# Start-up section: gate masks get a deeper ring, gate sums are split around the Toeplitz convolution, and the related stores, waits and matmul order move

A Trainium2 kernel in raw Bass, reviewed for correctness before it was run.

## The reference

~~~python
import numpy as np
import jax
import jax.numpy as jnp
def _softmax(x, axis=-1):
    return jax.nn.softmax(x, axis=axis)
def _gelu(x):
    return jax.nn.gelu(x, approximate=True)
def _silu(x):
    return jax.nn.silu(x)
def _sigmoid(x):
    return jax.nn.sigmoid(x)
def _layernorm(x, axis=-1, eps=1e-05):
    m = jnp.mean(x, axis=axis, keepdims=True)
    v = jnp.var(x, axis=axis, keepdims=True)
    return (x - m) / jnp.sqrt(v + eps)
def _scatter_add(tgt, idx, src, axis=0):
    return tgt.at[idx].add(src)
def _segment_sum(src, seg, n):
    return jax.ops.segment_sum(src, seg, n)
kernel_name = 'mk_decoder_postln_d1_seqx_r8_6a2b5c'
def setup_inputs(seed: int=0):
    np.random.seed(seed)
    _w = jnp.asarray
    def _rec_inputs():
        import jax
        import jax.numpy as jnp
        _rk = jax.random.key(seed)
        x = -0.0005207 + 1.001 * jax.random.normal(jax.random.fold_in(_rk, 1), (32, 64, 128), jnp.float32)
        _lenS = 64 - jax.random.randint(jax.random.fold_in(_rk, 7), (32,), 0, max(1, 64 // 4) + 1, jnp.int32)
        _lenS2 = 64 - jax.random.randint(jax.random.fold_in(_rk, 8), (32,), 0, max(1, 64 // 4) + 1, jnp.int32)
        _ctx_512P = jax.random.normal(jax.random.fold_in(_rk, 11), (32, 16, 64), jnp.float32)
        _ctx_512c = jax.random.dirichlet(jax.random.fold_in(_rk, 511), 0.3 * jnp.ones((16,), jnp.float32), (32, 64))
        _ctx_512t = jnp.einsum('bsk,bkd->bsd', _ctx_512c, _ctx_512P)
        _ctx_512t = _ctx_512t * jax.lax.rsqrt(jnp.mean(jnp.square(_ctx_512t)) + 1e-12) * 0.953939
        ctx_512 = 0.502058 + 0.29099 * (_ctx_512t + 0.3 * jax.random.normal(jax.random.fold_in(_rk, 611), (32, 64, 64), jnp.float32))
        itok_BxS2xS_0_7 = jax.random.randint(jax.random.fold_in(_rk, 12), (32, 64, 64), 0, 8, jnp.int32)
        return (x, ctx_512, itok_BxS2xS_0_7)
    x, ctx_512, itok_BxS2xS_0_7 = _rec_inputs()
    def _L0_attn_setup():
        import jax, jax.numpy as jnp
        import numpy as np
        B, L, H, N = (8, 512, 128, 32)
        def _s4d_kernel(log_dt, A_real, A_imag, C_real, C_imag, seq_len):
            dt = jnp.exp(log_dt)[:, None]
            A = -jnp.exp(A_real) + 1j * A_imag
            dtA = A * dt
            C = (C_real + 1j * C_imag) * (jnp.exp(dtA) - 1.0) / A
            vand = jnp.exp(dtA[:, :, None] * jnp.arange(seq_len, dtype=jnp.float32))
            return 2.0 * jnp.einsum('hn,hnl->hl', C, vand).real
        key = jax.random.key(seed)
        k0, k1, k2, k3 = jax.random.split(key, 4)
        u = jax.random.normal(k0, (B, L, H), jnp.float32)
        log_dt = jnp.log(0.001) + jax.random.uniform(k1, (H,), jnp.float32) * (jnp.log(0.1) - jnp.log(0.001))
        A_real = jnp.full((H, N), jnp.log(0.5), jnp.float32)
        A_imag = jnp.broadcast_to(jnp.pi * jnp.arange(N, dtype=jnp.float32), (H, N))
        C_real = jax.random.normal(k2, (H, N), jnp.float32) * 0.5 ** 0.5
        C_imag = jax.random.normal(k3, (H, N), jnp.float32) * 0.5 ** 0.5
        D = jnp.asarray(0.0, jnp.float32)
        return dict(u=u, log_dt=log_dt, A_real=A_real, A_imag=A_imag, C_real=C_real, C_imag=C_imag, D=D)
    _L0_attn_all = _L0_attn_setup()
    _L0_attn_in = {k: v for k, v in _L0_attn_all.items() if k in ('log_dt', 'A_real', 'A_imag', 'C_real', 'C_imag', 'D')}
    del _L0_attn_all
    def _L0_xattn_setup():
        import jax, jax.numpy as jnp
        import numpy as np
        key = jax.random.key(seed)
        k1, k2, k3, k4, k5 = jax.random.split(key, 5)
        B, K, S, E, I, D = (4, 2, 64, 8, 128, 256)
        x = jax.random.normal(k1, (B, S, I), dtype=jnp.float32)
        weights = jax.random.uniform(k2, (B, K, S), dtype=jnp.float32)
        ensembles = jax.random.randint(k3, (B, K, S), 0, E, dtype=jnp.int64)
        lim1 = float(np.sqrt(6.0 / (D + I)))
        proj_in = jax.random.uniform(k4, (E, D, I), dtype=jnp.float32, minval=-lim1, maxval=lim1)
        proj_out = jax.random.uniform(k5, (E, I, D), dtype=jnp.float32, minval=-lim1, maxval=lim1)
        return {'x': x, 'weights': weights, 'ensembles': ensembles, 'proj_in': proj_in, 'proj_out': proj_out}
    _L0_xattn_all = _L0_xattn_setup()
    _L0_xattn_in = {k: v for k, v in _L0_xattn_all.items() if k in ('proj_in', 'proj_out')}
    del _L0_xattn_all
    def _L0_ffn_setup():
        import jax, jax.numpy as jnp
        import numpy as np
        B, S, D_MODEL, D_FF = (4, 256, 128, 512)
        def _quantum_transform(hidden, theta, w_real, w_imag):
            imag = w_imag * jnp.sin(theta + hidden * 0.1)
            quantum_phase = jnp.cos(theta) * w_real + jnp.sin(theta) * w_imag
            return hidden + quantum_phase * imag * 0.1
        key = jax.random.key(seed)
        ks = jax.random.split(key, 8)
        return {'x': jax.random.normal(ks[0], (B, S, D_MODEL), dtype=jnp.float32), 'W1': jax.random.normal(ks[1], (D_MODEL, D_FF), dtype=jnp.float32) * (1.0 / np.sqrt(D_MODEL)), 'b1': jnp.zeros((D_FF,), dtype=jnp.float32), 'quantum_phases': jax.random.normal(ks[2], (D_FF,), dtype=jnp.float32) * (2.0 * np.pi), 'quantum_weights_real': jax.random.normal(ks[3], (D_FF,), dtype=jnp.float32) * 0.1, 'quantum_weights_imag': jax.random.normal(ks[4], (D_FF,), dtype=jnp.float32) * 0.1, 'W2': jax.random.normal(ks[5], (D_FF, D_MODEL), dtype=jnp.float32) * (1.0 / np.sqrt(D_FF)), 'b2': jnp.zeros((D_MODEL,), dtype=jnp.float32)}
    _L0_ffn_all = _L0_ffn_setup()
    _L0_ffn_in = {k: v for k, v in _L0_ffn_all.items() if k in ('W1', 'b1', 'quantum_phases', 'quantum_weights_real', 'quantum_weights_imag', 'W2', 'b2')}
    del _L0_ffn_all
    return {'x': x, 'ctx_512': ctx_512, 'itok_BxS2xS_0_7': itok_BxS2xS_0_7, 'L0_attn_log_dt': _L0_attn_in['log_dt'], 'L0_attn_A_real': _L0_attn_in['A_real'], 'L0_attn_A_imag': _L0_attn_in['A_imag'], 'L0_attn_C_real': _L0_attn_in['C_real'], 'L0_attn_C_imag': _L0_attn_in['C_imag'], 'L0_attn_D': _L0_attn_in['D'], 'L0_xattn_proj_in': _L0_xattn_in['proj_in'], 'L0_xattn_proj_out': _L0_xattn_in['proj_out'], 'L0_ffn_W1': _L0_ffn_in['W1'], 'L0_ffn_b1': _L0_ffn_in['b1'], 'L0_ffn_quantum_phases': _L0_ffn_in['quantum_phases'], 'L0_ffn_quantum_weights_real': _L0_ffn_in['quantum_weights_real'], 'L0_ffn_quantum_weights_imag': _L0_ffn_in['quantum_weights_imag'], 'L0_ffn_W2': _L0_ffn_in['W2'], 'L0_ffn_b2': _L0_ffn_in['b2']}
def reference(x, ctx_512, itok_BxS2xS_0_7, L0_attn_log_dt, L0_attn_A_real, L0_attn_A_imag, L0_attn_C_real, L0_attn_C_imag, L0_attn_D, L0_xattn_proj_in, L0_xattn_proj_out, L0_ffn_W1, L0_ffn_b1, L0_ffn_quantum_phases, L0_ffn_quantum_weights_real, L0_ffn_quantum_weights_imag, L0_ffn_W2, L0_ffn_b2):
    import jax
    import jax.numpy as jnp
    def _L0_attn_ref(u, log_dt, A_real, A_imag, C_real, C_imag, D):
        import jax, jax.numpy as jnp
        import numpy as np
        B, L, H, N = (8, 512, 128, 32)
        def _s4d_kernel(log_dt, A_real, A_imag, C_real, C_imag, seq_len):
            dt = jnp.exp(log_dt)[:, None]
            A = -jnp.exp(A_real) + 1j * A_imag
            dtA = A * dt
            C = (C_real + 1j * C_imag) * (jnp.exp(dtA) - 1.0) / A
            vand = jnp.exp(dtA[:, :, None] * jnp.arange(seq_len, dtype=jnp.float32))
            return 2.0 * jnp.einsum('hn,hnl->hl', C, vand).real
        seq_len = u.shape[1]
        K = _s4d_kernel(log_dt, A_real, A_imag, C_real, C_imag, seq_len)
        n_fft = 2 * seq_len
        u_f = jnp.fft.rfft(u, n=n_fft, axis=1)
        k_f = jnp.fft.rfft(K, n=n_fft, axis=-1).T
        y = jnp.fft.irfft(u_f * k_f[None], n=n_fft, axis=1)[:, :seq_len]
        y = y + D * u
        return jax.nn.gelu(y, approximate=False)
    def _L0_xattn_ref(x, weights, ensembles, proj_in, proj_out):
        import jax, jax.numpy as jnp
        import numpy as np
        E = proj_in.shape[0]
        h = jax.nn.relu(jnp.einsum('edi,bsi->bsed', proj_in, x))
        o = jnp.einsum('eid,bsed->bsei', proj_out, h)
        onehot = jax.nn.one_hot(ensembles, E, dtype=x.dtype)
        gate = jnp.einsum('bks,bkse->bse', weights, onehot)
        return jnp.einsum('bsei,bse->bsi', o, gate)
    def _L0_ffn_ref(x, W1, b1, quantum_phases, quantum_weights_real, quantum_weights_imag, W2, b2):
        import jax, jax.numpy as jnp
        import numpy as np
        B, S, D_MODEL, D_FF = (4, 256, 128, 512)
        def _quantum_transform(hidden, theta, w_real, w_imag):
            imag = w_imag * jnp.sin(theta + hidden * 0.1)
            quantum_phase = jnp.cos(theta) * w_real + jnp.sin(theta) * w_imag
            return hidden + quantum_phase * imag * 0.1
        hidden = jnp.einsum('bsd,df->bsf', x, W1) + b1
        q = _quantum_transform(hidden, quantum_phases, quantum_weights_real, quantum_weights_imag)
        act = jax.nn.relu(q)
        return jnp.einsum('bsf,fd->bsd', act, W2) + b2
    x = _layernorm(x + _L0_attn_ref(x, L0_attn_log_dt, L0_attn_A_real, L0_attn_A_imag, L0_attn_C_real, L0_attn_C_imag, L0_attn_D), axis=-1)
    x = _layernorm(x + _L0_xattn_ref(x, ctx_512, itok_BxS2xS_0_7, L0_xattn_proj_in, L0_xattn_proj_out), axis=-1)
    x = _layernorm(x + _L0_ffn_ref(x, L0_ffn_W1, L0_ffn_b1, L0_ffn_quantum_phases, L0_ffn_quantum_weights_real, L0_ffn_quantum_weights_imag, L0_ffn_W2, L0_ffn_b2), axis=-1)
    return x
_drawn_inputs = setup_inputs
def setup_inputs(seed=0):
    import zlib
    import numpy as np
    out = dict(_drawn_inputs(seed))
    spreads = {'L0_attn_A_real': (-0.6931471824645996, 0.6),
     'L0_ffn_b1': (0.0, 0.1),
     'L0_ffn_b2': (0.0, 0.1)}
    factors = {'L0_ffn_quantum_phases': 8.0,
     'L0_ffn_quantum_weights_real': 34.969,
     'L0_ffn_quantum_weights_imag': 8.0}
    for name, (base, spread) in spreads.items():
        noise = np.random.default_rng([zlib.crc32(name.encode()), seed]).standard_normal(out[name].shape)
        drawn = base * np.exp(spread * noise) if base else spread * noise
        out[name] = jnp.asarray(drawn.astype(out[name].dtype))
    for name, factor in factors.items():
        out[name] = (out[name] * factor).astype(out[name].dtype)
    return out
~~~

## The kernel before

This version passed the check below.

Parts that the change does not touch are left out, as marked.

~~~python
from contextlib import ExitStack
import concourse.bass as bass
from concourse import mybir
F32 = mybir.dt.float32
F32R = mybir.dt.float32r
I32 = mybir.dt.int32
ALU = mybir.AluOpType
ACT = mybir.ActivationFunctionType
AX_X = mybir.AxisListType.X
P = 128
TWO_PI_HI = 6.28125
TWO_PI_LO = 0.0019353071795864769
INV_TWO_PI = 0.15915494309189535
ROUND = 12582912.0
PI_BELOW = 3.1415925
TWO_PI_BELOW = 6.283185
EPS = 1e-5
def view(ap, dims, shift=0):
    return bass.AP(ap.tensor, ap.offset + shift, [list(ap.ap[0])] + [list(d) for d in dims])
SLOTS = {
    "y_turn": -16, "z1": -15, "stats1": -14, "var1": -13, "rstd1": -12, "norm1a": -11, "norm1b": -10,
    "xt_turn": -9, "xt_high": -8, "xt_low": -7,
    "o_evac": 19, "o_turn": 20, "z2": 21, "stats2": 22, "var2": 23, "rstd2": 24, "norm2": 25,
    "x2_turn": 27, "x2_high": 28, "x2_low": 29,
    "f_first": 31, "f_turn": 33, "f_hid": 34, "f_frac": 34, "f_sine": 35, "f_mix": 36, "f_high": 38, "f_low": 39,
    "f_second": 41,
    "y_evac": 56, "out_turn": 62, "z3": 63, "stats3": 64, "var3": 65, "rstd3": 66, "norm3": 68,
}
PER_BLOCK = {"f_first", "f_turn", "f_hid", "f_frac", "f_sine", "f_mix", "f_high", "f_low", "f_second"}
F_STEP = (4, 4, 3, 1)
def s4d_moe_ffn_decoder(nc, x, x_rev, gate_w, gate_id, s4d_par, w_in, w_out, w1, w2, ffn_par,
                        kpad, gates, y_dram, out):
    T = x.shape[1]
    L = gate_w.shape[0] // 2
    H = x.shape[0]
    N = (s4d_par.shape[1] - 2) // 4
    B = T // L
    E, F = gates.shape[0], w1.shape[1]
    NB = w_in.shape[1] // P
    DH = NB // E
    GT = 512
    G = T // GT
    TG = GT // P
    BG = GT // L
    FB = F // P
    LAG = 4
    RING = 5
    JC = 4
    HH = H // 2 // JC
    HQ = H // 4
    assert H == P and L == 64 and B == 32 and FB == 4 and NB == 16 and G == 4 and N == 32 and E == 8
    with ExitStack() as ctx:
        def sb(name, shape, dt=F32):
            return ctx.enter_context(nc.sbuf_tensor(name, shape, dt))
        def sem(name):
            return ctx.enter_context(nc.semaphore(name))
        GS = E * GT
        NGB = 3
        gbuf = sb("gbuf", [P, NGB * GS])
        gate_g = [gbuf[:, i * GS:(i + 1) * GS] for i in range(NGB)]
        prod = gate_g[0]
        win_raw, wout_raw = gate_g[1][:, 0:NB * P], gate_g[1][:, NB * P:2 * NB * P]
        ids = gate_g[2][:, 0:1024].bitcast(I32)
        gws = gate_g[2][:, 1024:2048]
        mask = [gate_g[2][:, 2048 + 1024 * i:3072 + 1024 * i] for i in range(2)]
        tbuf = sb("tbuf", [P, H // 2 * L])
        toep = tbuf[:, :].rearrange("p (c v) -> p c v", c=2)
        hid = [tbuf[:, 512 * i:512 * i + 512] for i in range(FB)]
        turn = [tbuf[:, 2048 + 512 * i:2560 + 512 * i] for i in range(FB)]
        xs = sb("xs", [P, T])
        scr = sb("scr", [P, 7168])
        xrev = scr[:, 0:2048]
        gsum = scr[:, 2048:4096]
        y_gelu = scr[:, 4096:6144]
        w1_raw = scr[:, 6144:6656]
        w2_raw = scr[:, 6656:7168]
        gated = [scr[:, 512 * i:512 * i + 512] for i in range(RING)]
        whole = [scr[:, 2560 + 512 * i:3072 + 512 * i] for i in range(2)]
        o_sb = scr[:, 6144:6656]
        y_sb = scr[:, 6656:7168]
        y_t = [scr[:, 4096 + 512 * i:4608 + 512 * i] for i in range(2)]
        fin = [scr[:, 5120:5632], y_t[0]]
        xt_h, xt_l = sb("xt_h", [P, T], F32R), sb("xt_l", [P, T], F32R)
        win_h, win_l = sb("win_h", [P, NB * P], F32R), sb("win_l", [P, NB * P], F32R)
        wout_h, wout_l = sb("wout_h", [P, NB * P], F32R), sb("wout_l", [P, NB * P], F32R)
        w1_h, w1_l = sb("w1_h", [P, F], F32R), sb("w1_l", [P, F], F32R)
        w2_h, w2_l = sb("w2_h", [P, F], F32R), sb("w2_l", [P, F], F32R)
        hb_h, hb_l = sb("hb_h", [P, RING, GT], F32R), sb("hb_l", [P, RING, GT], F32R)
        x2_h, x2_l = sb("x2_h", [P, GT], F32R), sb("x2_l", [P, GT], F32R)
        AR = 3
        act_h, act_l = sb("act_h", [P, AR, GT], F32R), sb("act_l", [P, AR, GT], F32R)
        ones = sb("ones", [P, P])
        ident = sb("ident", [P, P])
        pairs = sb("pairs", [P, 32])
        nhalf = sb("nhalf", [P, TG])
        warm = sb("warm", [P, 1])
        kp = sb("kp", [P, 2 * L])
        kt = sb("kt", [L, P])
        fc = sb("fc", [P, 4 * FB + 1])
        s4 = sb("s4", [P, 4 * N + 2])
        ar, ai, cr, ci = (s4[:, N * i:N * i + N] for i in range(4))
        ldt, dsk = s4[:, 4 * N:4 * N + 1], s4[:, 4 * N + 1:4 * N + 2]
        NA = N + FB
        ang, kturn, rest, sn, sh, cs, tq = (sb(n, [P, NA]) for n in ("ang", "kturn", "rest", "sn", "sh", "cs", "tq"))
        dt_ = sb("dt_", [P, 1])
        ea, dre, mag, zm, are, den, inv, t0, t1, t2, t3 = (
# ... lines 107 to 122 left out
        bank = ctx.enter_context(nc.psum_tensor("bank", [P, 8, 512], F32))
        o_ps, y_ps = bank[:, 0, :], bank[:, 3, :]
        HR = 3
        h_ps = [bank[:, 4 + i, :] for i in range(HR)]
        def f_ps(m):
            return h_ps[m % FB - 2] if m >= FB * G - 2 else bank[:, 1 + m % 2, :]
        t_ps = bank[:, 7, :]
        names = """nhalf kzero kturn kt par ids gws xrev x win wout w1 w2 ffn kpad ystore gstore
            cst exp dre mag rest sin zm zhi inv den pp pq red kp qpow
            whi wlo mask gsum gev conv gelu yturn z1 var1 rstd1 xn1 xt xth xtl
            in gated hi lo out oev ot z2 var2 rstd2 xn2 x2t x2h x2l
            fin turn whole fev frac sine mix ah ahp al fout yev yt z3 var3 rstd3 res dchain pchain stats1 stats2 stats3"""
        S = {n: sem("s_" + n) for n in names.split()}
# ... lines 136 to 148 left out
        def due(stage, t):
            for g in range(G):
                if stage in PER_BLOCK:
                    for f in range(FB):
                        if slot(stage, g, f) == t:
                            return FB * g + f
                elif slot(stage, g) == t and (g > 0 or SLOTS[stage] > 0):
                    return g
            return None
        LAST_SLOT = slot("norm3", G - 1)
        TB = 2 * FB + 1
        TE = G * FB - 2
        turn_read = {"y_turn": S["z1"], "xt_turn": S["xtl"], "o_turn": S["z2"], "x2_turn": S["x2l"],
                     "out_turn": S["z3"]}
        turns = [(stage, g) for t in range(LAST_SLOT + 1) for stage in turn_read
                 if (g := due(stage, t)) is not None]
        block = ctx.enter_context(nc.Block())
        @block.sync
        def _(sp):
            sp.dma_start(s4[:, :], s4d_par).then_inc(S["par"], 16)
            sp.dma_start(fc[:, :], ffn_par).then_inc(S["ffn"], 16)
            sp.wait_ge(S["kzero"], 1)
            sp.dma_start(bass.AP(kpad.tensor, 0, [[2 * L * HQ, 4], [L, HQ], [1, L]]), kp[:, 0:L]) \
                .then_inc(S["kpad"], 16)
            sp.dma_start(ids, gate_id).then_inc(S["ids"], 16)
            sp.dma_start(gws, gate_w).then_inc(S["gws"], 16)
            sp.dma_start(win_raw, w_in).then_inc(S["win"], 16)
            sp.dma_start(wout_raw, w_out).then_inc(S["wout"], 16)
            sp.dma_start(xrev, x_rev).then_inc(S["xrev"], 16)
            sp.dma_start(w1_raw, w1).then_inc(S["w1"], 16)
            sp.dma_start(w2_raw, w2).then_inc(S["w2"], 16)
            sp.dma_start(xs[:, :], x).then_inc(S["x"], 16)
            sp.wait_ge(S["kt"], 1)
            sp.dma_start(bass.AP(kpad.tensor, L * HQ, [[HQ, L], [2 * L * HQ, 4], [1, HQ]]),
                         kt[:, :].rearrange("l (q h) -> l q h", q=4)).then_inc(S["kpad"], 16)
            sp.wait_ge(S["kpad"], 32)
            for c in range(2):
                for r in range(2):
                    sp.dma_start(toep[L * r:L * r + L, c, :],
                                 bass.AP(kpad.tensor, (2 * r + c) * 2 * L * HQ + HQ, [[HQ, L], [1, L * HQ]])) \
                        .then_inc(s_toep[2 * c + r], 16)
            sp.wait_ge(S["gev"], 2)
            for j in range(4):
                sp.dma_start(bass.AP(gates.tensor, j * T, [[T // 2, 2], [4 * T, 2], [1, T // 2]]),
                             gsum[32 * j:32 * j + 2, :].rearrange("q (a t) -> q a t", a=2)).then_inc(S["gstore"], 16)
            for c in range(2):
                sp.wait_ge(S["gelu"], c + 1)
                for j in range(JC):
                    sp.dma_start(bass.AP(y_dram.tensor, (j * 2 * HH + HH // 2 * c) * L,
                                         [[H * L, B], [HH * L, 2], [1, HH // 2 * L]]),
                                 view(y_gelu[32 * j:32 * j + 32, :], [[HH * L, 2], [1, HH // 2 * L]],
                                      HH // 2 * L * c)).then_inc(S["ystore"], 16)
            def load_gates(g, i):
                if g >= NGB:
                    sp.wait_ge(S["gated"], NB * (g - NGB + 1))
                half = E // 2
                sp.dma_start(gate_g[g % NGB][:, i * half * GT:(i + 1) * half * GT]
                             .rearrange("p (e t) -> p e t", e=half),
                             bass.AP(gates.tensor, i * half * T + g * GT, [[0, P], [T, half], [1, GT]])) \
                    .then_inc(s_gate[g][i], 16)
            def load_y(g):
                if g >= 2:
                    sp.wait_ge(S["yturn"], g - 1)
                sp.dma_start(y_t[g % 2].rearrange("h (b l) -> h b l", l=L),
                             bass.AP(y_dram.tensor, g * BG * H * L, [[L, H], [H * L, BG], [1, L]])) \
                    .then_inc(s_yload[g], 16)
            sp.wait_ge(S["ystore"], 16 * 2 * JC)
            load_y(0)
            sp.wait_ge(S["gstore"], 64)
            sp.wait_ge(S["red"], 1)
            load_gates(0, 0)
            load_gates(0, 1)
            load_y(1)
            sp.wait_ge(S["wlo"], 10)
            load_gates(1, 0)
            load_gates(1, 1)
            load_y(2)
            sp.wait_ge(S["gsum"], 16)
            load_gates(2, 0)
            load_gates(2, 1)
            load_y(3)
            load_gates(3, 0)
            load_gates(3, 1)
            for g in range(G):
                sp.wait_ge(S["res"], g + 1)
                sp.dma_start(grp(out, g), fin[g % 2]).then_inc(s_store[g % 2], 16)
            for i in range(2):
                sp.wait_ge(s_store[i], 16 * G // 2)
        @block.gpsimd
        def _(pool):
            chain = [0]
            def link(ins):
                chain[0] += 1
                ins.then_inc(S["pchain"], 1)
                pool.wait_ge(S["pchain"], chain[0])
            tt = nc.gpsimd.tensor_tensor
            nc.gpsimd.memset(nhalf[:, :], -0.5).then_inc(S["nhalf"], 1)
            nc.gpsimd.memset(pairs[:, :], 0.0).then_inc(S["cst"], 1)
            link(nc.gpsimd.memset(ones[:, :], 1.0))
            pool.wait_ge(S["cst"], 1)
            nc.gpsimd.affine_select(out=ident[:, :], in_=ones[:, :], compare_op=ALU.is_equal, fill=0.0,
                                    base=0, pattern=[[-1, P]], channel_multiplier=1).then_inc(S["cst"], 1)
            pool.wait_ge(S["cst"], 2)
            for q in range(2):
                nc.gpsimd.memset(pairs[L * q:L * q + L, q:q + 1], 1.0).then_inc(S["cst"], 1)
                pool.wait_ge(S["cst"], 3 + q)
            pool.wait_ge(S["par"], 16)
            pool.wait_ge(S["exp"], 1)
            nc.gpsimd.tensor_scalar(are[:, :], ea[:, :], -1.0, None, ALU.mult)
            tt(t0[:, :], ea[:, :], ea[:, :], ALU.mult)
            link(tt(t1[:, :], ai, ai, ALU.mult))
            link(tt(den[:, :], t0[:, :], t1[:, :], ALU.add))
            nc.gpsimd.tensor_scalar(den[:, :], den[:, :], 0.5, None, ALU.mult).then_inc(S["den"], 1)
            tt(t0[:, :], cr, are[:, :], ALU.mult)
            tt(t1[:, :], ci, ai, ALU.mult)
            tt(t2[:, :], ci, are[:, :], ALU.mult)
            link(tt(t3[:, :], cr, ai, ALU.mult))
            nri = tp[:, 0:2 * N]
            tt(nri[:, 0:N], t0[:, :], t1[:, :], ALU.add)
# ... lines 268 to 313 left out
                    tt(shift[k][:, :], nmean[k][:, :], rs[k][:, :], ALU.mult).then_inc(s_rstd[k], 1)
                else:
                    tt(rs[k][:, :], ve[k][:, :], nhalf[:, :], ALU.pow).then_inc(s_rstd[k], 1)
            def low(n):
                pool.wait_ge(S["hi"], n + 1)
                if n >= RING:
                    pool.wait_ge(S["out"], n - RING + 1)
                tt(hb_l[:, n % RING, :], gated[n % RING], hb_h[:, n % RING, :].bitcast(F32), ALU.subtract) \
                    .then_inc(S["lo"], 1)
            inv_std(0, 0)
            for t in range(LAST_SLOT + 1):
                for k in range(3):
                    g = due(f"rstd{k + 1}", t)
                    if g is not None:
                        inv_std(k, g)
                if t < NB * G:
                    low(t)
                if (m := due("f_high", t)) is not None and TB <= m < TE:
                    pool.wait_ge(S["mix"], m + 1)
                    pool.wait_ge(S["fout"], m - AR + 1)
                    nc.gpsimd.tensor_scalar(act_h[:, m % AR, :], hid[m % FB], 0.0, None, ALU.max) \
                        .then_inc(S["ahp"], 1)
        @block.scalar
        def _(act):
            av = nc.scalar.activation
            act.wait_ge(S["nhalf"], 1)
            av(warm[:, :], nhalf[:, 0:1], ACT.Exp)
            act.wait_ge(S["par"], 16)
            av(dt_[:, :], ldt, ACT.Exp)
            av(ea[:, :], ar, ACT.Exp).then_inc(S["exp"], 1)
            act.wait_ge(S["dre"], 1)
            av(mag[:, :], dre[:, :], ACT.Exp).then_inc(S["mag"], 1)
            act.wait_ge(S["rest"], 1)
            av(sn[:, :], rest[:, :], ACT.Sin)
            av(sh[:, :], rest[:, :], ACT.Sin, scale=0.5).then_inc(S["sin"], 1)
            for arrived, dst, raw in (("win", win_h, win_raw), ("wout", wout_h, wout_raw), ("w1", w1_h, w1_raw),
                                      ("w2", w2_h, w2_raw)):
                act.wait_ge(S[arrived], 16)
                av(dst[:, :], raw, ACT.Copy).then_inc(S["whi"], 1)
            act.wait_ge(S["kturn"], 1)
            av(kt[:, :], bank[0:L, 0, 0:P], ACT.Copy).then_inc(S["kt"], 1)
            for a in range(2):
                act.wait_ge(S["gsum"], 8 * (a + 1))
                av(gsum[:, 1024 * a:1024 * a + 1024], bank[:, 4 + 2 * a:6 + 2 * a, :].rearrange("p a b -> p (a b)"),
                   ACT.Copy).then_inc(S["gev"], 1)
            for c in range(2):
                act.wait_ge(S["conv"], c + 1)
                av(view(y_gelu, [[2 * GT, 2], [1, GT]], c * GT), bank[:, 2 * c:2 * c + 2, :], ACT.Gelu) \
                    .then_inc(S["gelu"], 1)
            def normalise(buf, k, g, done, tiles=range(TG)):
                act.wait_ge(s_rstd[k], g + 1)
                for c in tiles:
                    last = av(buf[:, c * P:(c + 1) * P], buf[:, c * P:(c + 1) * P], ACT.Identity,
                              bias=shift[k][:, c:c + 1], scale=rs[k][:, c:c + 1])
                last.then_inc(done, 1)
            def xt_high(g):
                act.wait_ge(S["xt"], g + 1)
                av(grp(xt_h, g), t_ps, ACT.Copy).then_inc(S["xth"], 1)
            for tiles in (range(TG // 2), range(TG // 2, TG)):
                normalise(grp(xs, 0), 0, 0, S["xn1"], tiles)
            xt_high(0)
            def high(n):
                act.wait_ge(S["gated"], n + 1)
                if n >= RING:
                    act.wait_ge(S["out"], n - RING + 1)
                av(hb_h[:, n % RING, :], gated[n % RING], ACT.Copy).then_inc(S["hi"], 1)
            def f_turn(m):
                f = m % FB
                act.wait_ge(S["fin"], m + 1)
                if m >= FB:
                    act.wait_ge(S["al"], m - FB + 1)
                av(turn[f], f_ps(m), ACT.Identity, bias=tbias[:, f:f + 1], scale=0.1 * INV_TWO_PI) \
                    .then_inc(S["turn"], 1)
                if m >= TB:
                    return
                act.wait_ge(S["turn"], m + 1)
                if m >= 2:
                    act.wait_ge(S["frac"], m - 1)
                av(whole[m % 2], turn[f], ACT.Copy, bias=ROUND).then_inc(S["whole"], 1)
            def f_hid(m):
                f = m % FB
                av(hid[f], f_ps(m), ACT.Identity, bias=fc[:, 3 * FB + f:3 * FB + f + 1]).then_inc(S["fev"], 1)
            def f_sine(m):
                act.wait_ge(S["frac"], m + 1)
                av(turn[m % FB], turn[m % FB], ACT.Sin, scale=-TWO_PI_BELOW).then_inc(S["sine"], 1)
            def f_high(m):
                act.wait_ge(S["mix"], m + 1)
                if m >= AR:
                    act.wait_ge(S["fout"], m - AR + 1)
                av(act_h[:, m % AR, :], hid[m % FB], ACT.Relu).then_inc(S["ah"], 1)
            for t in range(LAST_SLOT + 1):
# ... lines 405 to 437 left out
        def _(dve):
            chain = [0]
            def link(ins):
                chain[0] += 1
                ins.then_inc(S["dchain"], 1)
                dve.wait_ge(S["dchain"], chain[0])
            tt, ts, stt = nc.vector.tensor_tensor, nc.vector.tensor_scalar, nc.vector.scalar_tensor_tensor
            nc.vector.memset(kp[:, 0:L], 0.0).then_inc(S["kzero"], 1)
            nc.vector.memset(qpow[:, 0:N], 1.0)
# ... lines 447 to 454 left out
            link(ts(kturn[:, :], kturn[:, :], ROUND, None, ALU.subtract))
            link(stt(rest[:, :], kturn[:, :], -TWO_PI_HI, ang[:, :], ALU.mult, ALU.add))
            link(stt(rest[:, :], kturn[:, :], -TWO_PI_LO, rest[:, :], ALU.mult, ALU.add))
            ts(rest[:, :], rest[:, :], PI_BELOW, -PI_BELOW, ALU.min, ALU.max).then_inc(S["rest"], 1)
            dve.wait_ge(S["den"], 1)
# ... lines 460 to 465 left out
            tt(z1[:, 0:N], mag[:, :], cs[:, 0:N], ALU.mult)
            link(stt(z1[:, N:2 * N], mag[:, :], -1.0, sn[:, 0:N], ALU.mult, ALU.mult))
            ts(zm[:, :], z1[:, 0:N], -1.0, None, ALU.add).then_inc(S["zm"], 1)
            def square(dst, src):
                tt(td[:, 0:2 * N], src, src, ALU.mult)
                link(stt(dst[:, N:2 * N], src[:, 0:N], 2.0, src[:, N:2 * N], ALU.mult, ALU.mult))
                return tt(dst[:, 0:N], td[:, 0:N], td[:, N:2 * N], ALU.subtract)
            def times(dst, src, by, m):
                s3 = [[2 * N, m], [N, 2], [1, N]]
                tt(view(td[:, :], s3), view(src, s3), view(by[:, 0:N], [[0, m], [0, 2], [1, N]]), ALU.mult)
                link(tt(view(te[:, :], s3), view(src, s3), view(by[:, N:2 * N], [[0, m], [0, 2], [1, N]]), ALU.mult))
                s2 = [[2 * N, m], [1, N]]
                tt(view(dst, s2), view(td[:, :], s2), view(te[:, :], s2, N), ALU.subtract)
                return tt(view(dst, s2, N), view(td[:, :], s2, N), view(te[:, :], s2), ALU.add)
            def q_(c, m=1):
                return qpow[:, 2 * N * c:2 * N * (c + m)]
            link(square(q_(2), q_(1)))
            link(square(q_(4), q_(2)))
            for i in range(3):
                square(zhi[:, 2 * N * i:2 * N * (i + 1)], q_(4) if i == 0 else zhi[:, 2 * N * (i - 1):2 * N * i]) \
                    .then_inc(S["zhi"], 1)
                dve.wait_ge(S["zhi"], i + 1)
            link(times(q_(3), q_(2), q_(1), 1))
            times(q_(5, 3), q_(1, 3), q_(4), 3).then_inc(S["qpow"], 1)
            dve.wait_ge(S["qpow"], 1)
            for a, m, need in ((0, 4, 2), (4, 2, 3)):
                dve.wait_ge(S["pp"], need)
                part = prod[:, 16 * N * a:16 * N * (a + m)]
                link(tt(view(part, [[16 * N, m], [2 * N, 8], [1, 2 * N]]),
                        view(ppow[:, :], [[2 * N, m], [0, 8], [1, 2 * N]], 2 * N * a),
                        view(qpow[:, :], [[0, m], [2 * N, 8], [1, 2 * N]]), ALU.mult))
                nc.vector.tensor_reduce(kp[:, L + 8 * a:L + 8 * (a + m)], part.rearrange("p (l n) -> p l n", n=2 * N),
                                        AX_X, ALU.add)
            dve.wait_ge(S["pq"], 1)
            nc.vector.tensor_reduce(kp[:, L + 48:L + 64], view(prod[:, 6 * 16 * N:8 * 16 * N], [[2 * N, 16], [1, N]]),
                                    AX_X, ALU.add).then_inc(S["red"], 1)
            dve.wait_ge(S["red"], 1)
            ts(kp[:, L:L + 1], kp[:, L:L + 1], dsk, None, ALU.add).then_inc(S["kp"], 1)
            tt(tq[:, 0:FB], cs[:, N:NA], fc[:, FB:2 * FB], ALU.mult)
            link(tt(kturn[:, 0:FB], sn[:, N:NA], fc[:, 2 * FB:3 * FB], ALU.mult))
            link(tt(tq[:, 0:FB], tq[:, 0:FB], kturn[:, 0:FB], ALU.add))
            stt(cff[:, :], tq[:, 0:FB], 0.1, fc[:, 2 * FB:3 * FB], ALU.mult, ALU.mult)
            link(ts(tbias[:, :], rest[:, N:NA], INV_TWO_PI, None, ALU.mult))
            link(stt(tbias[:, :], fc[:, 3 * FB:4 * FB], 0.1 * INV_TWO_PI, tbias[:, :], ALU.mult, ALU.add))
            dve.wait_ge(S["ids"], 16)
            dve.wait_ge(S["gws"], 16)
            for e in range(E):
                if e >= 2:
                    dve.wait_ge(S["gsum"], 2 * (e - 1))
                stt(mask[e % 2], ids, float(e), gws, ALU.is_equal, ALU.mult).then_inc(S["mask"], 1)
            def stats(src, k):
                for c in range(TG):
                    last = nc.vector.bn_stats(stat[k][:, c, :], src[:, c * P:(c + 1) * P])
                last.then_inc(s_stats[k], 1)
            def variance(k, g):
                dve.wait_ge(s_stats[k], g + 1)
                for c in range(TG):
                    last = nc.vector.bn_aggr(mv[k][:, c, :], stat[k][:, c, :])
                link(last)
                if k != 1:
                    if g >= 1:
                        dve.wait_ge(s_rstd[k], g)
                    ts(nmean[k][:, :], view(mv[k][:, 0, :], [[2, TG]]), -1.0, None, ALU.mult)
                ts(ve[k][:, :], view(mv[k][:, 0, :], [[2, TG]], 1), EPS, None, ALU.add).then_inc(s_var[k], 1)
            def normalise(buf, k, g, done):
                dve.wait_ge(s_rstd[k], g + 1)
                for c in range(TG):
                    last = ts(buf[:, c * P:(c + 1) * P], buf[:, c * P:(c + 1) * P], mv[k][:, c, 0:1],
                              rs[k][:, c:c + 1], ALU.subtract, ALU.mult)
                last.then_inc(done, 1)
            def add_gelu(g):
                dve.wait_ge(S["yturn"], g + 1)
                if g == 0:
                    dve.wait_ge(S["x"], 16)
                tt(grp(xs, g), t_ps, grp(xs, g), ALU.add).then_inc(S["z1"], 1)
            def xt_low(g):
                dve.wait_ge(S["xth"], g + 1)
                tt(grp(xt_l, g), t_ps, grp(xt_h, g).bitcast(F32), ALU.subtract).then_inc(S["xtl"], 1)
            add_gelu(0)
            dve.wait_ge(S["z1"], 1)
            stats(grp(xs, 0), 0)
            variance(0, 0)
            xt_low(0)
            def gate_block(n):
                g, j = divmod(n, NB)
                if j % (NB // 2) == 0:
                    dve.wait_ge(s_gate[g][j // (NB // 2)], 16)
                dve.wait_ge(S["in"], n + 1)
                if n >= RING:
                    dve.wait_ge(S["hi"], n - RING + 1)
                    dve.wait_ge(S["lo"], n - RING + 1)
                e = j // DH
                stt(gated[n % RING], h_ps[n % HR], 0.0, gate_g[g % NGB][:, e * GT:(e + 1) * GT],
                    ALU.max, ALU.mult).then_inc(S["gated"], 1)
            def f_frac(m):
                if m < TB:
                    dve.wait_ge(S["whole"], m + 1)
                else:
                    dve.wait_ge(S["turn"], m + 1)
                    link(ts(whole[m % 2], turn[m % FB], ROUND, None, ALU.add))
                stt(turn[m % FB], whole[m % 2], ROUND, turn[m % FB], ALU.subtract, ALU.subtract) \
                    .then_inc(S["frac"], 1)
            def f_mix(m):
                f = m % FB
                dve.wait_ge(S["sine"], m + 1)
                stt(hid[f], turn[f], cff[:, f:f + 1], hid[f], ALU.mult, ALU.add).then_inc(S["mix"], 1)
            def f_low(m):
                if TB <= m < TE:
# ... lines 574 to 576 left out
                if m >= AR:
                    dve.wait_ge(S["fout"], m - AR + 1)
                stt(act_l[:, m % AR, :], hid[m % FB], 0.0, act_h[:, m % AR, :].bitcast(F32),
                    ALU.max, ALU.subtract).then_inc(S["al"], 1)
            for t in range(LAST_SLOT + 1):
                if t < NB * G:
                    gate_block(t)
                if (g := due("z1", t)) is not None:
                    add_gelu(g)
                if (g := due("xt_low", t)) is not None:
                    xt_low(g)
                for k, z, src in ((0, "z1", lambda g: grp(xs, g)), (1, "z2", lambda g: xn2[g % 3]),
                                  (2, "z3", lambda g: fin[g % 2])):
                    if (g := due(f"stats{k + 1}", t)) is not None:
                        dve.wait_ge(S[z], g + 1)
                        stats(src(g), k)
                    if (g := due(f"var{k + 1}", t)) is not None:
                        variance(k, g)
                if (g := due("z2", t)) is not None:
                    dve.wait_ge(S["ot"], g + 1)
                    tt(xn2[g % 3], t_ps, grp(xs, g), ALU.add).then_inc(S["z2"], 1)
                if (g := due("norm2", t)) is not None:
                    normalise(xn2[g % 3], 1, g, S["xn2"])
                if (g := due("x2_low", t)) is not None:
                    dve.wait_ge(S["x2h"], g + 1)
                    if g >= 1:
                        dve.wait_ge(S["fin"], FB * g)
                    tt(x2_l[:, :], t_ps, x2_h[:, :].bitcast(F32), ALU.subtract).then_inc(S["x2l"], 1)
                if (m := due("f_low", t)) is not None:
                    f_low(m)
                if (m := due("f_mix", t)) is not None:
                    f_mix(m)
                if (m := due("f_frac", t)) is not None:
                    f_frac(m)
                if (g := due("z3", t)) is not None:
                    dve.wait_ge(S["yt"], g + 1)
                    if g >= 2:
                        dve.wait_ge(s_store[g % 2], 16 * (g // 2))
                    tt(fin[g % 2], t_ps, xn2[g % 3], ALU.add).then_inc(S["z3"], 1)
        @block.tensor
        def _(pe):
            mm = nc.tensor.matmul
            pe.wait_ge(S["cst"], 4)
            pe.wait_ge(S["kp"], 1)
            nc.tensor.transpose(bank[0:L, 0, 0:P], kp[:, L:2 * L], ident[:, :]).then_inc(S["kturn"], 1)
            for e in range(E):
                pe.wait_ge(S["mask"], e + 1)
                for i in range(2):
                    mm(bank[32 * (e % 4):32 * (e % 4) + 32, 4 + 2 * (e // 4) + i, :], pairs[:, :],
                       mask[e % 2][:, i * 512:(i + 1) * 512], start=True, stop=True).then_inc(S["gsum"], 1)
            pe.wait_ge(S["xrev"], 16)
            xr = xrev.rearrange("p (b h) -> p h b", b=B)
            for c in range(2):
                pe.wait_ge(s_toep[2 * c], 16)
                pe.wait_ge(s_toep[2 * c + 1], 16)
                for i in range(HH // 2):
                    for r in range(2):
                        for j in range(JC):
                            last = mm(bank[32 * j:32 * j + 32, 2 * c + r, i * L:(i + 1) * L],
                                      xr[L * r:L * r + L, HH * j + HH // 2 * c + i, :],
                                      view(toep[L * r:L * r + L, c, :], [[HQ, L]], HH // 2 * j + i), start=True, stop=True)
                last.then_inc(S["conv"], 1)
            def three(dst, wh, wl, vh, vl, first, last):
                mm(dst, wh, vh, start=first, stop=False)
                mm(dst, wl, vh, start=False, stop=False)
                return mm(dst, wh, vl, start=False, stop=last)
            def turn4(dst, src, done):
                for c in range(TG):
                    last = nc.tensor.transpose(dst[:, c * P:(c + 1) * P], src[:, c * P:(c + 1) * P], ident[:, :])
                last.then_inc(S[done], 1)
            def y_turn(g):
                pe.wait_ge(s_yload[g], 16)
                turn4(t_ps, y_t[g % 2], "yturn")
            def xt_turn(g):
                pe.wait_ge(S["xn1"], 2 * g + 2)
                turn4(t_ps, grp(xs, g), "xt")
            pe.wait_ge(S["gev"], 2)
            y_turn(0)
            xt_turn(0)
            pe.wait_ge(S["wlo"], 10)
            def before_read(stage, g):
                i = turns.index((stage, g))
                before, k = turns[i - 1] if i else ("xt_turn", 0)
                pe.wait_ge(turn_read[before], k + 1)
            def first_product(n):
                g, j = divmod(n, NB)
                if j == 0:
                    pe.wait_ge(S["xtl"], g + 1)
                if n >= HR:
                    pe.wait_ge(S["gated"], n - HR + 1)
                w = slice(j * P, (j + 1) * P)
                three(h_ps[n % HR], win_h[:, w], win_l[:, w], grp(xt_h, g), grp(xt_l, g), True, True) \
                    .then_inc(S["in"], 1)
            def second_product(n):
                g, j = divmod(n, NB)
                if n == 0:
                    pe.wait_ge(S["gelu"], 2)
                if j == 0 and g >= 1:
                    pe.wait_ge(S["oev"], g)
                pe.wait_ge(S["lo"], n + 1)
                w = slice(j * P, (j + 1) * P)
                r = n % RING
                three(o_ps, wout_h[:, w], wout_l[:, w], hb_h[:, r, :], hb_l[:, r, :], j == 0, j == NB - 1) \
                    .then_inc(S["out"], 1)
            def f_first(m):
                f = m % FB
                if f == 0:
                    pe.wait_ge(S["x2l"], m // FB + 1)
                if m >= FB * G - 2:
                    pe.wait_ge(S["gated"], NB * G)
                elif m >= 2:
                    pe.wait_ge(S["fev"], m - 1)
                w = slice(f * P, (f + 1) * P)
                three(f_ps(m), w1_h[:, w], w1_l[:, w], x2_h[:, :], x2_l[:, :], True, True) \
                    .then_inc(S["fin"], 1)
            def f_second(m):
                f = m % FB
                if f == 0 and m >= FB:
                    pe.wait_ge(S["yev"], m // FB)
                pe.wait_ge(S["al"], m + 1)
                w = slice(f * P, (f + 1) * P)
                r = m % AR
                three(y_ps, w2_h[:, w], w2_l[:, w], act_h[:, r, :], act_l[:, r, :], f == 0, f == FB - 1) \
                    .then_inc(S["fout"], 1)
            for t in range(LAST_SLOT + 1):
# ... lines 702 to 711 left out
                if (g := due("o_turn", t)) is not None:
                    before_read("o_turn", g)
                    pe.wait_ge(S["oev"], g + 1)
                    turn4(t_ps, o_sb, "ot")
                if (g := due("x2_turn", t)) is not None:
                    before_read("x2_turn", g)
                    pe.wait_ge(S["xn2"], g + 1)
                    turn4(t_ps, xn2[g % 3], "x2t")
                if (g := due("out_turn", t)) is not None:
                    before_read("out_turn", g)
                    pe.wait_ge(S["yev"], g + 1)
                    turn4(t_ps, y_sb, "yt")
                if (m := due("f_first", t)) is not None:
# ... lines 725 to 727 left out
def kernel(**inputs):
# ... lines 729 to 735 left out
    t = b * l
    experts, d, _ = a['L0_xattn_proj_in'].shape
    f = a['L0_ffn_W1'].shape[1]
    def halves(v):
# ... lines 740 to 742 left out
    laid = {
# ... lines 744 to 750 left out
        .reshape(4, 2, 2, 8, -1).transpose(1, 2, 0, 3, 4).reshape(h, -1),
        "w_in": a['L0_xattn_proj_in'].transpose(2, 0, 1).reshape(h, experts * d),
        "w_out": a['L0_xattn_proj_out'].reshape(experts, h, d // 128, 128).transpose(3, 0, 2, 1)
        .reshape(128, experts * d),
        "w1": a['L0_ffn_W1'],
        "w2": a['L0_ffn_W2'].reshape(f // 128, 128, h).transpose(1, 0, 2).reshape(128, f),
# ... lines 757 to 762 left out
    for name, v in laid.items():
        v = _np.ascontiguousarray(v)
        arrays[f"in_{name}_dram"] = v
        args.append(nc.dram_tensor(f"in_{name}_dram", v.shape, _mybir.dt.from_np(v.dtype), kind="ExternalInput").ap())
    fp32 = _mybir.dt.float32
    args.append(nc.dram_tensor("kpad", (h, 2 * l), fp32, kind="Internal").ap())
    args.append(nc.dram_tensor("gates", (experts, t), fp32, kind="Internal").ap())
    args.append(nc.dram_tensor("y_dram", (b, h, l), fp32, kind="Internal").ap())
    args.append(nc.dram_tensor("out_0_dram", (128, t), fp32, kind="ExternalOutput").ap())
# ... lines 772 to 776 left out
~~~

## The change

The change takes part of the gate computation off the path to the convolution. The mask ring grows from two buffers to six by borrowing the space of `prod`, which is no longer needed by then, so VectorE seldom waits for TensorE. TensorE sums experts 0 to 3 before the convolution and experts 4 to 7 after it. ScalarE evacuates the two halves around the Gelu calls, and the gate rows are stored after the y rows. Within the convolution the two row halves are now issued back to back, and two waits on the DMA queue that other waits already imply are removed.

~~~diff
--- before.py
+++ after.py
@@ -61,9 +61,12 @@
         prod = gate_g[0]
         win_raw, wout_raw = gate_g[1][:, 0:NB * P], gate_g[1][:, NB * P:2 * NB * P]
         ids = gate_g[2][:, 0:1024].bitcast(I32)
         gws = gate_g[2][:, 1024:2048]
-        mask = [gate_g[2][:, 2048 + 1024 * i:3072 + 1024 * i] for i in range(2)]
+        MR = 6
+        mask_ring = [gate_g[2][:, 2048:3072], gate_g[2][:, 3072:4096]] + \
+            [gate_g[0][:, 1024 * i:1024 * i + 1024] for i in range(4)]
+        mask = [mask_ring[e % MR] for e in range(E)]
         tbuf = sb("tbuf", [P, H // 2 * L])
         toep = tbuf[:, :].rearrange("p (c v) -> p c v", c=2)
         hid = [tbuf[:, 512 * i:512 * i + 512] for i in range(FB)]
         turn = [tbuf[:, 2048 + 512 * i:2560 + 512 * i] for i in range(FB)]
@@ -186,12 +189,8 @@
                 for r in range(2):
                     sp.dma_start(toep[L * r:L * r + L, c, :],
                                  bass.AP(kpad.tensor, (2 * r + c) * 2 * L * HQ + HQ, [[HQ, L], [1, L * HQ]])) \
                         .then_inc(s_toep[2 * c + r], 16)
-            sp.wait_ge(S["gev"], 2)
-            for j in range(4):
-                sp.dma_start(bass.AP(gates.tensor, j * T, [[T // 2, 2], [4 * T, 2], [1, T // 2]]),
-                             gsum[32 * j:32 * j + 2, :].rearrange("q (a t) -> q a t", a=2)).then_inc(S["gstore"], 16)
             for c in range(2):
                 sp.wait_ge(S["gelu"], c + 1)
                 for j in range(JC):
                     sp.dma_start(bass.AP(y_dram.tensor, (j * 2 * HH + HH // 2 * c) * L,
@@ -213,18 +212,20 @@
                              bass.AP(y_dram.tensor, g * BG * H * L, [[L, H], [H * L, BG], [1, L]])) \
                     .then_inc(s_yload[g], 16)
             sp.wait_ge(S["ystore"], 16 * 2 * JC)
             load_y(0)
+            sp.wait_ge(S["gev"], 2)
+            for j in range(4):
+                sp.dma_start(bass.AP(gates.tensor, j * T, [[T // 2, 2], [4 * T, 2], [1, T // 2]]),
+                             gsum[32 * j:32 * j + 2, :].rearrange("q (a t) -> q a t", a=2)).then_inc(S["gstore"], 16)
             sp.wait_ge(S["gstore"], 64)
-            sp.wait_ge(S["red"], 1)
             load_gates(0, 0)
             load_gates(0, 1)
             load_y(1)
             sp.wait_ge(S["wlo"], 10)
             load_gates(1, 0)
             load_gates(1, 1)
             load_y(2)
-            sp.wait_ge(S["gsum"], 16)
             load_gates(2, 0)
             load_gates(2, 1)
             load_y(3)
             load_gates(3, 0)
@@ -351,16 +352,18 @@
                 act.wait_ge(S[arrived], 16)
                 av(dst[:, :], raw, ACT.Copy).then_inc(S["whi"], 1)
             act.wait_ge(S["kturn"], 1)
             av(kt[:, :], bank[0:L, 0, 0:P], ACT.Copy).then_inc(S["kt"], 1)
-            for a in range(2):
+            def gate_rows(a):
                 act.wait_ge(S["gsum"], 8 * (a + 1))
                 av(gsum[:, 1024 * a:1024 * a + 1024], bank[:, 4 + 2 * a:6 + 2 * a, :].rearrange("p a b -> p (a b)"),
                    ACT.Copy).then_inc(S["gev"], 1)
+            gate_rows(0)
             for c in range(2):
                 act.wait_ge(S["conv"], c + 1)
                 av(view(y_gelu, [[2 * GT, 2], [1, GT]], c * GT), bank[:, 2 * c:2 * c + 2, :], ACT.Gelu) \
                     .then_inc(S["gelu"], 1)
+            gate_rows(1)
             def normalise(buf, k, g, done, tiles=range(TG)):
                 act.wait_ge(s_rstd[k], g + 1)
                 for c in tiles:
                     last = av(buf[:, c * P:(c + 1) * P], buf[:, c * P:(c + 1) * P], ACT.Identity,
@@ -509,11 +512,11 @@
             link(stt(tbias[:, :], fc[:, 3 * FB:4 * FB], 0.1 * INV_TWO_PI, tbias[:, :], ALU.mult, ALU.add))
             dve.wait_ge(S["ids"], 16)
             dve.wait_ge(S["gws"], 16)
             for e in range(E):
-                if e >= 2:
-                    dve.wait_ge(S["gsum"], 2 * (e - 1))
-                stt(mask[e % 2], ids, float(e), gws, ALU.is_equal, ALU.mult).then_inc(S["mask"], 1)
+                if e >= MR:
+                    dve.wait_ge(S["gsum"], 2 * (e - MR + 1))
+                stt(mask[e], ids, float(e), gws, ALU.is_equal, ALU.mult).then_inc(S["mask"], 1)
             def stats(src, k):
                 for c in range(TG):
                     last = nc.vector.bn_stats(stat[k][:, c, :], src[:, c * P:(c + 1) * P])
                 last.then_inc(s_stats[k], 1)
@@ -618,25 +621,28 @@
             mm = nc.tensor.matmul
             pe.wait_ge(S["cst"], 4)
             pe.wait_ge(S["kp"], 1)
             nc.tensor.transpose(bank[0:L, 0, 0:P], kp[:, L:2 * L], ident[:, :]).then_inc(S["kturn"], 1)
-            for e in range(E):
-                pe.wait_ge(S["mask"], e + 1)
-                for i in range(2):
-                    mm(bank[32 * (e % 4):32 * (e % 4) + 32, 4 + 2 * (e // 4) + i, :], pairs[:, :],
-                       mask[e % 2][:, i * 512:(i + 1) * 512], start=True, stop=True).then_inc(S["gsum"], 1)
+            def gate_sums(experts):
+                for e in experts:
+                    pe.wait_ge(S["mask"], e + 1)
+                    for i in range(2):
+                        mm(bank[32 * (e % 4):32 * (e % 4) + 32, 4 + 2 * (e // 4) + i, :], pairs[:, :],
+                           mask[e][:, i * 512:(i + 1) * 512], start=True, stop=True).then_inc(S["gsum"], 1)
+            gate_sums(range(E // 2))
             pe.wait_ge(S["xrev"], 16)
             xr = xrev.rearrange("p (b h) -> p h b", b=B)
             for c in range(2):
                 pe.wait_ge(s_toep[2 * c], 16)
                 pe.wait_ge(s_toep[2 * c + 1], 16)
                 for i in range(HH // 2):
-                    for r in range(2):
-                        for j in range(JC):
+                    for j in range(JC):
+                        for r in range(2):
                             last = mm(bank[32 * j:32 * j + 32, 2 * c + r, i * L:(i + 1) * L],
                                       xr[L * r:L * r + L, HH * j + HH // 2 * c + i, :],
                                       view(toep[L * r:L * r + L, c, :], [[HQ, L]], HH // 2 * j + i), start=True, stop=True)
                 last.then_inc(S["conv"], 1)
+            gate_sums(range(E // 2, E))
             def three(dst, wh, wl, vh, vl, first, last):
                 mm(dst, wh, vh, start=first, stop=False)
                 mm(dst, wl, vh, start=False, stop=False)
                 return mm(dst, wh, vl, start=False, stop=last)
~~~

## The check

The check is the build for the chip, then a run in the instruction-level simulator with its race detector on. The run must end, and the outputs must be finite and agree with the reference within bounds. The ways it can end:

A. it passes
B. a data race: two accesses to the same memory (SBUF, PSUM or DRAM) that nothing orders, a PSUM bank conflict among them
C. a semaphore race: a wait that different increments can meet, or an increment or clear that is not ordered with a wait and can change what the wait sees
D. deadlock or hang: instructions wait on each other for ever, whether the build finds the cycle, the simulator stops, or the run times out
E. NaN or inf turns up in an output or on the way
F. wrong values: finite, but they differ from the reference by more than the check allows
G. a read of memory that was never written or still holds another tile's data, or an access out of bounds
H. the build refuses the kernel: no space, an operand or instruction that the hardware rules do not allow, or a check of the builder such as low-precision accumulation
I. the chip stops the program with an error

## The review, before the run

**Mask ring over `prod` (least trusted).** `mask[2]` to `mask[5]` cover `gate_g[0][:, 0:4096]`, which is all of `prod`.
- The last VectorE reader of `prod` is the reduce that increments `red`. VectorE passes `dve.wait_ge(S["red"], 1)` well before the first mask.
- The GpSimd share, columns 3072 to 4095, is ordered by `dve.wait_ge(S["pq"], 1)` before that reduce. Its code is not shown. The earlier kernel also overwrote this region by DMA, and every path to that DMA ran through `pq`, so a later GpSimd access would have raced there too.

**Ring reuse.** With MR = 6 only experts 6 and 7 reuse a buffer.
- Expert 6 overwrites `mask[0]` after `gsum >= 2`, which is expert 0's two matmuls.
- Expert 7 overwrites `mask[1]` after `gsum >= 4`.
- TensorE reads `mask[e]` after `mask >= e + 1`. Only TensorE increments `gsum` and only VectorE increments `mask`.

**Removed waits on the sync queue.**
- `load_gates(0, ·)` overwrites masks 2 to 5, and `load_gates(2, ·)` overwrites ids, gws and masks 0, 1, 6, 7.
- Both follow `sp.wait_ge(S["gev"], 2)`. The second `gev` needs `gate_rows(1)`, which waits for `gsum` 16, so all 16 mask matmuls are complete.
- Those matmuls needed `mask` 8, so VectorE has finished reading ids and gws. VectorE passed `red` before any mask.
- The dropped `red` and `gsum` waits are therefore implied.

**Deadlock.**
- ScalarE evacuates `kt` before `gate_rows(0)`, so the Toeplitz load does not depend on the gates.
- `gate_rows(0)` needs `gsum` 8 from `gate_sums(range(E // 2))`, issued before the convolution. It needs masks 0 to 3, which have no `gsum` wait.
- The convolution needs `s_toep`, and Gelu needs `conv`.
- The second gate sums need masks up to 8, and VectorE's largest wait is `gsum >= 4`, already met by the first half.
- The sync engine waits for `gelu`, `ystore` 128, then `gev` 2. None of these needs a later DMA. `y_turn(0)` needs `gev` 2 and `s_yload[0]`, and both arrive.

**PSUM banks.**
- Experts 0 to 3 write banks 4 and 5, and experts 4 to 7 write 6 and 7. The convolution uses 0 and 1 for c = 0, then 2 and 3.
- `gate_rows(0)` reads 4 and 5 while TensorE writes 0 to 3. Gelu for c = 1 reads 2 and 3 while TensorE writes 6 and 7. The Trainium skill's PSUM page makes only same bank and quadrant a collision, so these overlaps are safe.
- Convolution writes to bank 0 follow the `kt` read through `kt`, `kpad` and `s_toep`.
- `t_ps` (bank 7) and `h_ps` (4 to 6) are written only after TensorE's `gev` 2 wait.
- Each evacuation reads fully written data: four experts fill four quadrants of 32 partitions, and two matmuls fill the two banks.

**Reordered convolution.** The swap of `j` and `r` keeps the same set of matmuls. Each has `start=True, stop=True` on its own columns, so nothing accumulates. The two row halves go to different banks (`2 * c + r`), so neighbouring row tiles never share one. The last instruction is still j = 3, r = 1, so `conv` keeps its meaning.

**Aliases in `scr`.**
- `gated[4]` and `whole` overlap `gsum`. The `gstore` 64 wait precedes `load_gates(0, 0)`, whose semaphore VectorE needs before its first gated block.
- `y_t[0]` overlaps `y_gelu`, and `load_y(0)` still follows `ystore` 128.
- `gated[0]` to `gated[3]` overlap `xrev`. They follow `in`, which TensorE raises after the convolution.

**DRAM and numerics.** The `gates` stores complete before the loads through `gstore` 64. Values, dtypes and instruction shapes are unchanged, and no SBUF is added.

Chances: A 93%, B 3%, C 1%, D 1%, E 0.3%, F 0.7%, G 0.5%, H 0.3%, I 0.2%.
Forecast: A

## The result

The version passed the check.

## Which parts matter

Each of these was run through the same check:

- the change without its part at lines 190 to 218 (from `sp.wait_ge(S["gev"], 2)`) of the kernel before: passed the check

## Why

The full version ran and passed. The transitive argument for the dropped waits therefore agrees with the race detector.

**Masks in the space of `prod`.** `mask_ring` takes the whole of `gate_g[0]`, which is also `prod`.
- VectorE's last reads of `prod` end in the reduce marked `.then_inc(S["red"], 1)`.
- VectorE then passes `dve.wait_ge(S["red"], 1)` before its first mask.
- GpSimd's share is ordered by `dve.wait_ge(S["pq"], 1)`. The GpSimd lines that touch it are left out, so this rests on the wait and on the passing run.

**Reuse of the ring.** `if e >= MR:` holds for experts 6 and 7 only. They wait for `gsum` 2 and 4, which are the matmuls of experts 0 and 1, the earlier users of those two buffers. A count smaller by 2 would let expert 6 overwrite `mask[0]` with nothing to order it against TensorE's reads (not run).

**The dropped `red` and `gsum` waits.** `sp.wait_ge(S["gev"], 2)` stands before the gate loads. The second `gev` comes from `gate_rows(1)`, which waits for `gsum` 16. Those matmuls waited for `mask` 8, and VectorE raised the masks only after `red`. One wait therefore covers `prod`, ids, gws and all masks. Waiting for `gev` 1 there would break two things (not run):
- the second half of `gsum` could be stored before ScalarE writes it;
- `load_gates(0, ·)` could overwrite masks 4 and 5 while TensorE still needs them.

**The left-out run.** The run without the part at lines 190 to 218 has the `gev` wait and the gate stores directly after the Toeplitz loads, and it keeps the `red` wait. It passed.
- Moving the stores behind the y stores is therefore not needed for correctness.
- ScalarE now raises the second `gev` after both Gelu calls. In that run the sync engine reaches the y stores late, but nothing on the way to `gev` 2 needs a y store.
- The split does set a limit. In code order a `gev` 2 wait must stand after the loads that raise `s_toep`. If the sync engine held that wait before the loads, TensorE would wait at `pe.wait_ge(s_toep[2 * c], 16)`, which precedes its second gate sums. `gsum` would stop at 8, and `gev` would never reach 2 (not run).

**Engine order.** On TensorE only the first half of the gate sums stands before the convolution, and masks 0 to 5 need no `gsum`. ScalarE runs `gate_rows(0)`, both Gelu calls, then `gate_rows(1)`, which matches TensorE's order.

**PSUM.** Gate sums use banks 4 to 7 and the convolution uses 0 to 3. ScalarE reads banks 4 and 5, 0 and 1, or 2 and 3 while TensorE writes others. The turns in bank 7 and the products in banks 4 to 6 come after `pe.wait_ge(S["gev"], 2)`.

**Reordered convolution.** Row half `r` always writes bank `2 * c + r`, so the two row halves never share a bank. Each matmul has `start=True, stop=True` on output bytes of its own, so the order changes no value.

Not settled: what the left-out GpSimd lines do with `prod`, whether the change saves time, and each of the other parts on its own. The `red` wait is absent only from the full run. The `gsum` wait is absent from both runs.

## On a chip

The swapped loop puts matmuls of two row halves next to each other, and the Trainium skill's PSUM page says that different row tiles may not write one bank at the same time; by the code's `2 * c + r` they never do, but no run on a chip is shown. Whether the deeper mask ring and the split gate sums save time there is not shown either.

## The review in hindsight

The forecast was right. The deciding step was the chain for the removed waits: "The second `gev` needs `gate_rows(1)`, which waits for `gsum` 16, so all 16 mask matmuls are complete", carried on to `mask` 8 and `red`. It shows that both dropped waits were implied, where naming them redundant would not have been enough.

The deadlock walk also followed the new order on the four engines that the change touches, with real counts. It noted that VectorE's largest wait is `gsum >= 4`, met by the first half of the sums.

The review treated the place of the `gev` wait only as it stands, behind the y stores. It did not ask how far forward that wait could go. The run with the earlier place passed, and by the code the limit is the Toeplitz loads. This is an omission of scope and not an error.

For the GpSimd part of `prod` it argued from the wait on `pq` and from the earlier kernel's DMA over the same bytes, which was the best support available with those lines left out.

## What to carry to other kernels

When a change removes a wait, write out the chain by which a remaining wait implies it, engine by engine with counts, down to the last access to the bytes that the wait protected. When a phase is split around another phase, walk every engine's order again, because a wait for the second half now also depends on everything in between. When matmuls of different row tiles of one tiling mode are brought next to each other with nothing that orders them, check that they do not write the same PSUM bank and quadrant, which the skill's PSUM page makes a collision.
